# A change to a kernel

A Trainium2 kernel in raw Bass. Each change is traced through the code before it is run; then its result is given, and at the end why.

## The inputs

From the reference program:

~~~python
kernel_name = 'mk_gnn_preln_d4_gnn_r16_55f4eb'
~~~

The reference program's inputs, by name, type and shape:

~~~text
x: float32 [6250, 128]
src: int32 [200000]
dst: int32 [200000]
L0_gnn_W: float32 [128, 128]
L0_gnn_b: float32 [128]
L1_gnn_W: float32 [128, 128]
L1_gnn_b: float32 [128]
L2_gnn_W_in: float32 [128, 128]
L2_gnn_b_in: float32 [128]
L2_gnn_W_out: float32 [128, 128]
L2_gnn_b_out: float32 [128]
L2_gnn_w_ih: float32 [384, 256]
L2_gnn_w_hh: float32 [384, 128]
L2_gnn_b_ih: float32 [384]
L2_gnn_b_hh: float32 [384]
L3_gnn_W1: float32 [128, 128]
L3_gnn_a1_src: float32 [4, 32]
L3_gnn_a1_dst: float32 [4, 32]
L3_gnn_b1: float32 [128]
L3_gnn_g1: float32 [128]
L3_gnn_beta1: float32 [128]
L3_gnn_W2: float32 [128, 128]
L3_gnn_a2_src: float32 [4, 32]
L3_gnn_a2_dst: float32 [4, 32]
L3_gnn_b2: float32 [128]
L3_gnn_g2: float32 [128]
L3_gnn_beta2: float32 [128]
~~~

## The kernel

This version passes the check below. Parts that the changes do not touch are left out, as marked.

~~~python
import concourse.bass as bass
from concourse import mybir
from contextlib import ExitStack
def gnn_kernel(nc, a, out, stop_after=9):
    f32, bf16 = mybir.dt.float32, mybir.dt.bfloat16
    i32, u32, i16, u16 = mybir.dt.int32, mybir.dt.uint32, mybir.dt.int16, mybir.dt.uint16
    ALU, ACT, AX = mybir.AluOpType, mybir.ActivationFunctionType, mybir.AxisListType
    ds = bass.ds
    P = 128
    N, D = a["x"].shape
    E = a["src"].shape[0]
    NB = -(-N // P)
    NP = NB * P
    TAIL = N - (NB - 1) * P
    H, FH = a["L3_gnn_a1_src"].shape
    EPS = 1e-5
    SLOPE = 0.2
    RW = D + H
    G = 8
    HALVES = 2
    TILES = -(-E // P)
    STEPS = -(-(TILES + NB - 1) // (G * HALVES)) * G * HALVES
    TILES = STEPS - NB + 1
    GROUPS = STEPS // G
    ROWS = TILES * P
    EP = 125
    EC = E // EP
    assert EP * EC == E and EC % (2 * G) == 0
    CH = -(-TILES // P)
    NO_KEY = 20000
    FAR = -1.0e30
    MG = 7
    NMG = NB // MG
    assert MG * NMG == NB
    PER_BANK = 3
    def dram(name, shape, dt):
        return nc.dram_tensor(name, shape, dt, kind="Internal").ap()
    list_d = [dram(f"edge_list{l}", [ROWS, 2], i32) for l in range(2)]
    table_d = [dram(f"table{k}", [NP, RW], f32) for k in range(5)]
    spill_d = dram("gathered_rows", [GROUPS, P, G * RW], f32)
    ctx = ExitStack()
    with ctx:
        def sb(name, shape, dt):
            return ctx.enter_context(nc.sbuf_tensor(name, shape, dt))
        def sem(name):
            return ctx.enter_context(nc.semaphore(name))
        X = sb("X", [P, NB, D], f32)
        TAB = sb("TAB", [P, NB, RW], f32)
        ACC = sb("ACC", [P, NB, RW], f32)
        U = sb("U", [P, 2, NB * RW], f32)
        UA = U[:, 0, 0:NB * D].rearrange("p (b f) -> p b f", f=D)
        UB = U[:, 1, 0:NB * D].rearrange("p (b f) -> p b f", f=D)
        ACC2 = U[:, 1, :].rearrange("p (b f) -> p b f", f=RW)
        rows = sb("rows", [P, HALVES, G, RW], f32)
        onehot = sb("onehot", [P, HALVES, G, P], f32)
        far = onehot[:, :, :, :].rearrange("p h g d -> p h (g d)").bitcast(bf16)
        ohT = sb("ohT", [P, G, P], f32)
        other = [sb(f"other{l}", [P, STEPS], u16) for l in range(2)]
        rel_key = [sb(f"rel_key{l}", [P, STEPS + G], i16) for l in range(2)]
        block_of = [sb(f"block_of{l}", [1, STEPS + G], i32) for l in range(2)]
        idx_slot = sb("idx_slot", [P, HALVES, G], u32)
        rec_slot = sb("rec_slot", [EP, HALVES, G, 2], i32)
        first_tile = [sb(f"first_tile{l}", [1, NB], i32) for l in range(2)]
        dinv = sb("dinv", [P, NB], f32)
        stat = sb("stat", [P, 4, NB], f32)
        deg = sb("deg", [P, NB], f32)
        has = sb("has", [P, 2, NB], f32)
        inv = sb("inv", [P, 2, NB], f32)
        M = sb("M", [P, NB, H], f32)
        T2 = sb("T2", [P, NB, 2 * H], f32)
        wself = sb("wself", [P, NB, H], f32)
        wtmp = sb("wtmp", [P, NB, H], f32)
        small = sb("small", [P, HALVES, G, H], f32)
        small2 = sb("small2", [P, HALVES, G, H], f32)
        tmax = sb("tmax", [P, G, H], f32)
        iota_row = sb("iota_row", [P, P], f32)
        ident = sb("ident", [P, P], f32)
        below = sb("below", [P, P], f32)
        far_ident = sb("far_ident", [P, H, P], bf16)
        ones = sb("ones", [P, P], f32)
        pad_rec = sb("pad_rec", [(ROWS - E) // 8, 8, 2], i32)
        step_cnt = sb("step_cnt", [P, 2], f32)
        cnt = sb("cnt", [P, 4, NB], f32)
        cnt_i = sb("cnt_i", [P, NB], i32)
        W_names = ["L0_gnn_W", "L1_gnn_W", "L2_gnn_W_in", "L2_gnn_W_out", "L3_gnn_W1", "L3_gnn_W2"]
        Wt = sb("Wt", [P, len(W_names), D], f32)
        wih = sb("wih", [P, 2, 3 * D], f32)
# ... lines 88 to 92 left out
        def V(name):
            return vec[:, vec_names.index(name), :]
        def W(name):
            return Wt[:, W_names.index(name), :]
# ... lines 97 to 99 left out
                         .rearrange("p (k f) -> p k f", f=D) for t in range(2))
        a2 = sb("a2", [P, 2, D], f32)
        aT = sb("aT", [P, 2, D], f32)
        rz = sb("rz", [P, 2, D], f32)
        nn = sb("nn", [P, D], f32)
        gt = sb("gt", [P, D], f32)
        bn = ohT[:, 0:4, :]
        PS = ctx.enter_context(nc.psum_tensor("PS", [P, 8, 512], f32))
        s = {}
        for name in ["edges_loaded", "vec_loaded", "w_loaded", "x_loaded", "const_ready", "pad_ready", "pad_stored",
                     "counts_ready", "prefix_ready", "placed0", "placed1", "rec_copied", "rec_landed0", "rec_landed1",
                     "rec_issued", "scattered", "chunk_loaded", "chunk_split", "chunk_turned", "chunk_free",
                     "tables_ready", "idx_copied", "pool_turn", "rows_landed0", "rows_landed1", "rows_landed2", "rows_landed3",
                     "onehot_ready", "groups_done", "sums_used", "far_ready", "max_ready", "max_used", "spilled0",
                     "spilled1", "reload0", "reload1", "turned", "turn_copied", "expanded", "logits", "weights",
                     "weighted", "dve_chain", "var_ready", "sd_ready", "mm_src_ready", "stage_ready", "tr_done",
                     "stageT_ready", "mm_ready", "mm_used", "table_ready", "table_stored", "gru_src", "gru_stage",
                     "gru_tr", "gru_T", "gru_a", "gru_a2", "gru_a2T", "gru_aT", "gru_gates", "gru_rz", "gru_pre",
                     "gru_n", "gru_used", "bn_src", "bn_sum", "elu_src", "elu_exp", "self_logit", "self_w", "out_ready",
                     "out_stored", "act_turn", "dve_turn", "t2_ready", "deg_ready"]:
            s[name] = sem(name)
        block = ctx.enter_context(nc.Block())
        def need(eng, name, value):
            if not (isinstance(value, int) and value <= 0):
                eng.wait_ge(s[name], value)
        def pairs(eng, body, groups=GROUPS, peel_last=False):
            last = groups - HALVES if peel_last else groups
            for h in range(HALVES):
                body(h, h)
            with eng.Fori(HALVES, last - 1, HALVES) as g0:
                for h in range(HALVES):
                    body(g0 + h, h)
            for g in range(last, groups):
                body(g, g % HALVES)
        PASSES = [("deg", 0, None), ("agg", 0, 0), ("agg", 0, 1), ("agg", 0, 2), ("agg", 1, 2),
                  ("max", 0, 3), ("att", 0, None), ("max", 0, 4), ("att", 0, None)]
        PASSES = PASSES[0:{0: 1, 1: 2, 2: 3, 3: 5, 4: 7}.get(stop_after, 9)]
        gather_base = [GROUPS * sum(k in ("agg", "max") for k, _, _ in PASSES[:n]) for n in range(len(PASSES))]
        FIRST_MAX = 5
        max_base = [GROUPS * sum(k == "max" for k, _, _ in PASSES[:n]) for n in range(len(PASSES))]
        att_base = [GROUPS * sum(k == "att" for k, _, _ in PASSES[:n]) for n in range(len(PASSES))]
        def landed(n, g, h):
            return (g - h) * (16 * G // 2) + 16 * G * (landed_base(n) // 2 + 1)
        def landed_base(n):
            return gather_base[n] - (gather_base[FIRST_MAX] if n >= FIRST_MAX else 0)
        def landed_sem(n, h):
            return s[f"rows_landed{h + (2 if n >= FIRST_MAX else 0)}"]
        def spilled(n, g, h):
            return (g - h) * 8 + 16 * (max_base[n] // 2 + 1)
        def reloaded(n, g, h):
            return (g - h) * 8 + 16 * (att_base[n] // 2 + 1)
# ... lines 151 to 163 left out
        step_tab = U[:, 1, 2 * TILES:2 * TILES + STEPS + TILES]
        block_row = U[0:1, 0, 0:STEPS + TILES]
        zero_row = U[0:1, 0, STEPS + TILES:STEPS + 2 * TILES]
        def agg_slot(h, k):
            return PS[:, 3 * h + k // PER_BANK, (k % PER_BANK) * RW:(k % PER_BANK) * RW + RW]
        def exp_slot(k):
            return PS[:, 6, 2 * H * k:2 * H * (k + 1)]
        @block.sync
        def _(sp):
            for t, name in ((0, "src"), (1, "dst")):
                sp.dma_start((src_i, dst_i)[t],
                             a[name].rearrange("(p j) -> p j", p=EP)).then_inc(s["edges_loaded"], 16)
            for n, name in enumerate(vec_names):
                v = a[name]
                flat = v if len(v.shape) == 1 else v.rearrange("h f -> (h f)")
                sp.dma_start(vec[:, n, :], flat.partition_broadcast(P)).then_inc(s["vec_loaded"], 16)
            for n, name in enumerate(W_names):
                sp.dma_start(Wt[:, n, :], a[name]).then_inc(s["w_loaded"], 16)
            sp.dma_start(wih[:, :, :], a["L2_gnn_w_ih"].rearrange("(t p) n -> p t n", p=P)).then_inc(s["w_loaded"], 16)
            sp.dma_start(whh[:, :], a["L2_gnn_w_hh"]).then_inc(s["w_loaded"], 16)
            sp.dma_start(gru_b[:, 0, :], a["L2_gnn_b_ih"].rearrange("(o n) -> o n", o=1)).then_inc(s["w_loaded"], 16)
            sp.dma_start(gru_b[:, 1, :], a["L2_gnn_b_hh"].rearrange("(o n) -> o n", o=1)).then_inc(s["w_loaded"], 16)
            sp.wait_ge(s["pad_ready"], 3)
            sp.dma_start(X[:, 0:NB - 1, :], a["x"][0:(NB - 1) * P, :].rearrange("(b p) f -> p b f", p=P))\
              .then_inc(s["x_loaded"], 16)
            sp.dma_start(X[0:TAIL, NB - 1, :], a["x"][(NB - 1) * P:N, :]).then_inc(s["x_loaded"], 16)
            for l in range(2):
                sp.dma_start(list_d[l][E:ROWS, :].rearrange("(p j) x -> p j x", j=8), pad_rec[:, :, :])\
                  .then_inc(s["pad_stored"], 16)
            for l in range(2):
                sp.wait_ge(s["scattered"], l + 1)
                sp.wait_ge(s["pad_stored"], 32)
                sp.wait_ge(s["chunk_free"], l + 1)
                full = (CH - 1) * P * P
                sp.dma_start(chunk[:, 0:CH - 1, :],
                             list_d[l][0:full, :].rearrange("(c q e) x -> q c (e x)", q=P, e=P))\
                  .then_inc(s["chunk_loaded"], 16)
                sp.dma_start(chunk[0:TILES - (CH - 1) * P, CH - 1, :],
                             list_d[l][full:ROWS, :].rearrange("(q e) x -> q (e x)", e=P))\
                  .then_inc(s["chunk_loaded"], 16)
            def spill_at(g):
                return spill_d[g] if isinstance(g, int) else spill_d[ds(g, 1), :, :].rearrange("g p r -> (g p) r")
            for n, (kind, l, t) in enumerate(PASSES):
                if t is not None and l == 0:
                    sp.wait_ge(s["table_ready"], t + 1)
                    sp.dma_start(table_d[t].rearrange("(b p) f -> p b f", p=P), TAB[:, :, :])\
                      .then_inc(s["table_stored"], 16)
                if kind == "max":
                    def store(g, h):
                        sp.wait_ge(landed_sem(n, h), landed(n, g, h))
                        sp.dma_start(spill_at(g), rows[:, h, :, :].rearrange("p g r -> p (g r)"))\
                          .then_inc(s[f"spilled{h}"], 16)
                    pairs(sp, store)
                if kind == "att":
                    for h in range(HALVES):
                        sp.wait_ge(s[f"spilled{h}"], 8 * max_base[n])
                    def reload(g, h):
                        need(sp, "groups_done", n * GROUPS + g - 1)
                        sp.dma_start(rows[:, h, :, :].rearrange("p g r -> p (g r)"), spill_at(g))\
                          .then_inc(s[f"reload{h}"], 16)
                    pairs(sp, reload)
            sp.wait_ge(s["w_loaded"], 16 * (len(W_names) + 4))
            sp.wait_ge(s["out_ready"], 1)
            sp.dma_start(out[0:(NB - 1) * P, :].rearrange("(b p) f -> p b f", p=P), X[:, 0:NB - 1, :])\
              .then_inc(s["out_stored"], 16)
            sp.dma_start(out[(NB - 1) * P:N, :], X[0:TAIL, NB - 1, :]).then_inc(s["out_stored"], 16)
            sp.wait_ge(s["out_stored"], 32)
        @block.gpsimd
        def _(pool):
            g_ = nc.gpsimd
            g_.memset(X[:, NB - 1, :], 0.0).then_inc(s["pad_ready"], 1)
            g_.memset(pad_rec[:, :, 0:1], NO_KEY).then_inc(s["pad_ready"], 1)
            g_.memset(pad_rec[:, :, 1:2], 0).then_inc(s["pad_ready"], 1)
            g_.iota(iota_row[:, :], pattern=[[1, P]], base=0, channel_multiplier=0,
                    allow_small_or_imprecise_dtypes=True).then_inc(s["const_ready"], 1)
            g_.memset(ones[:, :], 1.0).then_inc(s["const_ready"], 1)
            g_.memset(ident[:, :], 0.0).then_inc(s["const_ready"], 1)
            g_.memset(below[:, :], 0.0).then_inc(s["const_ready"], 1)
            g_.memset(far_ident[:, :, :], 0.0).then_inc(s["const_ready"], 1)
            pool.wait_ge(s["const_ready"], 5)
            g_.affine_select(out=ident[:, :], in_=ident[:, :], compare_op=ALU.not_equal, fill=1.0, base=0,
                             pattern=[[-1, P]], channel_multiplier=1).then_inc(s["const_ready"], 1)
            g_.affine_select(out=below[:, :], in_=below[:, :], compare_op=ALU.is_ge, fill=1.0, base=0,
                             pattern=[[-1, P]], channel_multiplier=1).then_inc(s["const_ready"], 1)
            g_.affine_select(out=far_ident[:, :, :], in_=far_ident[:, :, :], compare_op=ALU.not_equal, fill=FAR,
                             base=0, pattern=[[0, H], [-1, P]], channel_multiplier=1).then_inc(s["const_ready"], 1)
            for l in range(2):
                pool.wait_ge(s[f"placed{l}"], 3)
                def scatter(g, h, l=l):
                    n_col = EC // G
                    if not (isinstance(g, int) and g + l * n_col < HALVES):
                        pool.wait_ge(s[f"rec_landed{h}"], (g - h) * 64 + l * n_col * 64)
                        pool.sem_inc(s["pool_turn"])
                    g_.tensor_copy(rec_slot[:, h, :, :], rec[l][:, ds(g * G, G), :]).then_inc(s["rec_copied"], 1)
                    g_.tensor_copy(idx_slot[0:EP, h, :], place[l][:, ds(g * G, G)]).then_inc(s["rec_copied"], 1)
                    pool.wait_ge(s["rec_copied"], g * 2 + (2 + l * n_col * 2))
                    pool.sem_inc(s["pool_turn"])
                    for k in range(G):
# ... lines 262 to 265 left out
                for h in range(HALVES):
                    pool.wait_ge(s[f"rec_landed{h}"], 64 * (EC // G) * (l + 1))
                pool.sem_inc(s["scattered"])
            for n, (kind, l, t) in enumerate(PASSES):
# ... lines 270 to 294 left out
        def _(act):
            c_ = nc.scalar
            sqrts = [0]
            def sqrt_of(ap):
                sqrts[0] += 1
                act.wait_ge(s["var_ready"], sqrts[0])
                c_.activation(ap, ap, ACT.Sqrt).then_inc(s["sd_ready"], 1)
            mms = [0]
            def dense_copies(src):
                n = mms[0]
                mms[0] += 1
                act.wait_ge(s["mm_src_ready"], n + 1)
                with act.Fori(0, NMG, 1) as g:
                    c_.activation(stage[:, :, :], src[:, ds(g * MG, MG), 0:D], ACT.Copy).then_inc(s["stage_ready"], 1)
                    act.wait_ge(s["tr_done"], g + (NMG * n + 1))
                    c_.activation(stageT[:, :, :].rearrange("p k f -> p (k f)"), PSf[:, 0:MG * D], ACT.Copy)\
                      .then_inc(s["stageT_ready"], 1)
# ... lines 312 to 322 left out
            sqrt_of(stat[:, 0, :])
            act.wait_ge(s["gru_src"], 1)
            with act.Fori(0, NB, 1) as b:
                c_.activation(stage[:, 0, :], TAB[:, ds(b, 1), 0:D], ACT.Copy).then_inc(s["gru_stage"], 1)
                c_.activation(stage[:, 1, :], ACC[:, ds(b, 1), 0:D], ACT.Copy).then_inc(s["gru_stage"], 1)
                c_.activation(stage[:, 2, :], ACC2[:, ds(b, 1), 0:D], ACT.Copy).then_inc(s["gru_stage"], 1)
                act.wait_ge(s["gru_tr"], b + 1)
                c_.activation(stageT[:, 0:3, :].rearrange("p k f -> p (k f)"), PS[:, 0, 0:3 * D], ACT.Copy)\
                  .then_inc(s["gru_T"], 1)
                act.wait_ge(s["gru_a2T"], b + 1)
                c_.activation(aT[:, :, :].rearrange("p k f -> p (k f)"), PS[:, 2, 0:2 * D], ACT.Copy)\
                  .then_inc(s["gru_aT"], 1)
                act.wait_ge(s["gru_gates"], b + 1)
                c_.activation(rz[:, :, :].rearrange("p k f -> p (k f)"), PS[:, 3, 0:2 * D], ACT.Sigmoid)\
                  .then_inc(s["gru_rz"], 1)
                act.wait_ge(s["gru_pre"], b + 1)
                c_.activation(nn[:, :], nn[:, :], ACT.Tanh).then_inc(s["gru_n"], 1)
            if stop_after < 4:
                return
            sqrt_of(stat[:, 0, :])
            atts = [n for n, (kind, _, _) in enumerate(PASSES) if kind == "att"]
            for j, n in enumerate(atts):
                dense_copies(UA)
                def turn(g):
                    act.wait_ge(s["turned"], g + (att_base[n] + 1))
                    if not (isinstance(g, int) and g + att_base[n] < 1):
                        act.wait_ge(s["expanded"], g + att_base[n])
                    c_.activation(ohT[:, :, :].rearrange("p k e -> p (k e)"), PSf[:, 6 * 512:6 * 512 + G * P], ACT.Copy)\
                      .then_inc(s["turn_copied"], 1)
                turn(0)
                def att(g, h):
                    act.wait_ge(s["logits"], g + (att_base[n] + 1))
                    c_.activation(rows[:, h, :, D:RW], small[:, h, :, :], ACT.Exp).then_inc(s["weights"], 1)
                    if not (isinstance(g, int) and g + 1 >= GROUPS):
                        turn(g + 1)
                pairs(act, att, peel_last=True)
                act.wait_ge(s["self_logit"], j + 1)
                c_.activation(wself[:, :, :], wtmp[:, :, :], ACT.Exp).then_inc(s["self_w"], 1)
                sqrt_of(bn[:, 2, :])
                act.wait_ge(s["elu_src"], j + 1)
                c_.activation(UB, UB, ACT.Exp).then_inc(s["elu_exp"], 1)
        @block.tensor
        def _(pe):
            t_ = nc.tensor
            pe.wait_ge(s["const_ready"], 8)
            for l in range(2):
                pe.wait_ge(s["counts_ready"], l + 1)
                t_.matmul(PS[0:EP, 0, 0:NB], ones[0:EP, 0:EP], cnt[0:EP, 0, :], start=True, stop=True)
                t_.matmul(PS[0:EP, 1, 0:NB], below[0:EP, 0:EP], cnt[0:EP, 0, :], start=True, stop=True)\
                  .then_inc(s["prefix_ready"], 1)
            def turn_tables(l):
                for x in range(2):
                    pe.wait_ge(s["chunk_split"], 4 * l + 2 * x + 2)
                    for c in range(CH):
                        n = min(P, TILES - c * P)
                        last = t_.transpose(PSf[:, c * P:c * P + n], split[0:n, c, :], ident[0:n, 0:n])
                    last.then_inc(s["chunk_turned"], 1)
            mms = [0]
            def dense(weight):
# ... lines 382 to 385 left out
                with pe.Fori(0, NMG, 1) as g:
                    pe.wait_ge(s["stage_ready"], g + (NMG * n + 1))
                    for k in range(MG):
                        last = t_.transpose(PSf[:, k * P:(k + 1) * P], stage[:, k, :], ident[:, :])
                    last.then_inc(s["tr_done"], 1)
                    pe.wait_ge(s["stageT_ready"], g + (NMG * n + 1))
                    pe.wait_ge(s["mm_used"], g + (NMG * n + 1))
                    for k in range(MG):
                        last = t_.matmul(PSf[:, 1024 + k * P:1024 + (k + 1) * P], stageT[:, k, :], weight,
                                         start=True, stop=True)
                    last.then_inc(s["mm_ready"], 1)
            def psum_free(n, g):
                need(pe, "sums_used", n * GROUPS if isinstance(g, int) and g < HALVES else g + (n * GROUPS - 1))
            def sum_pass(n, kind, l):
                def body(g, h):
                    pe.wait_ge(s["onehot_ready"], g + (n * GROUPS + 1))
                    if kind == "agg":
                        pe.wait_ge(landed_sem(n, h), landed(n, g, h))
                    psum_free(n, g)
                    for k in range(G):
                        if kind == "agg":
                            last = t_.matmul(agg_slot(h, k), onehot[:, h, k, :], rows[:, h, k, :], start=True, stop=True)
                        else:
                            last = t_.matmul(agg_slot(h, k)[:, 0:1], onehot[:, h, k, :], ones[:, 0:1],
                                             start=True, stop=True)
                    last.then_inc(s["groups_done"], 1)
                pairs(pe, body)
            def max_pass(n):
                def body(g, h):
                    pe.wait_ge(s["onehot_ready"], g + (n * GROUPS + 1))
                    pe.wait_ge(landed_sem(n, h), landed(n, g, h))
                    if isinstance(g, int) and g == 0:
                        psum_free(n, g)
                    for k in range(G):
                        if not (isinstance(g, int) and g + max_base[n] < 1):
                            pe.wait_ge(s["max_used"], g * G + ((max_base[n] - 1) * G + k + 1))
                        t_.matmul(PS[:, k, :], far[:, h, k * P:(k + 1) * P],
                                  far_ident[:, :, :].rearrange("p h e -> p (h e)"), start=True, stop=False)
                        for hd in range(H):
                            last = t_.matmul(PS[:, k, hd * P:(hd + 1) * P],
                                             rows[:, h, k, D + hd:D + hd + 1].broadcast_to([P, P]), ident[:, :],
                                             start=False, stop=(hd == H - 1))
                        last.then_inc(s["max_ready"], 1)
                    pe.wait_ge(s["max_ready"], g * G + (max_base[n] + 1) * G)
                    pe.sem_inc(s["groups_done"])
                pairs(pe, body)
            def att_pass(n):
                regs = [pe.alloc_register(f"pe_block{k}_{n}") for k in range(G)]
                def expand(g, h):
                    if isinstance(g, int) and g == 0:
                        psum_free(n, 0)
                    pe.wait_ge(s["onehot_ready"], g + (n * GROUPS + 1))
                    if not (isinstance(g, int) and g + att_base[n] < 1):
                        pe.wait_ge(s["logits"], g + att_base[n])
                    for k in range(G):
                        last = t_.transpose(PSf[:, 6 * 512 + k * P:6 * 512 + (k + 1) * P], onehot[:, h, k, :],
                                            ident[:, :])
                    last.then_inc(s["turned"], 1)
                    pe.load(regs, block_of[0][0:1, ds(g * G, G)])
                    blocks = [pe.snap(r, min_val=0, max_val=NB - 1) for r in regs]
                    pe.wait_ge(s["turn_copied"], g + (att_base[n] + 1))
                    for k in range(G):
                        last = t_.matmul(exp_slot(k), ohT[:, k, :], T2[:, ds(blocks[k], 1), :],
                                         start=True, stop=True)
                    last.then_inc(s["expanded"], 1)
                pe.wait_ge(s["t2_ready"], att_base[n] // GROUPS + 1)
                expand(0, 0)
                def body(g, h):
                    if not (isinstance(g, int) and g + 1 >= GROUPS):
                        expand(g + 1, 1 - h)
                    pe.wait_ge(s["weighted"], g + (att_base[n] + 1))
                    psum_free(n, g)
                    for k in range(G):
                        last = t_.matmul(agg_slot(h, k), onehot[:, h, k, :], rows[:, h, k, :], start=True, stop=True)
                    last.then_inc(s["groups_done"], 1)
                pairs(pe, body, peel_last=True)
            def column_sums(view, n):
                pe.wait_ge(s["bn_src"], n)
                flat = view.rearrange("p b f -> p (b f)")
                for c in range((NB - 1) // 4):
                    t_.matmul(PS[:, 6, :], ones[:, :], flat[:, c * 512:(c + 1) * 512], start=(c == 0), stop=False)
                t_.matmul(PS[:, 6, 0:D], ones[0:TAIL, :], view[0:TAIL, NB - 1, :], start=False, stop=True)\
                  .then_inc(s["bn_sum"], 1)
# ... lines 469 to 514 left out
        def _(dve):
            v_ = nc.vector
            chained = [0]
            def link(ins):
                chained[0] += 1
                ins.then_inc(s["dve_chain"], 1)
                dve.wait_ge(s["dve_chain"], chained[0])
            def looped(i, per):
                count = [0]
                start = chained[0]
                def link_in(ins):
                    count[0] += 1
                    assert count[0] <= per
                    ins.then_inc(s["dve_chain"], 1)
                    dve.wait_ge(s["dve_chain"], i * per + (start + count[0]))
                return link_in
            tick = dict(placed=0, var=0, mm=0, table=0)
            def place_list(l, key, oth):
                turn_i = mask.bitcast(i32)
                link(v_.tensor_scalar(turn_i, key, 7, None, ALU.arith_shift_right))
                link(v_.tensor_copy(key_block, turn_i))
                v_.tensor_copy(rec[l][:, :, 0], key).then_inc(s[f"placed{l}"], 1)
                v_.tensor_copy(rec[l][:, :, 1], oth).then_inc(s[f"placed{l}"], 1)
                with dve.Fori(0, NB, 1) as b:
                    lk = looped(b, 1)
                    lk(v_.tensor_scalar(mask, key_block, iota_row[0:EP, ds(b, 1)], 0.0, ALU.is_equal, ALU.add,
                                        accum_out=cnt[0:EP, 0, ds(b, 1)]))
                chained[0] += NB
                link(v_.memset(pos, -1.0))
                dve.sem_inc(s["counts_ready"])
                dve.wait_ge(s["prefix_ready"], l + 1)
                total, upto, start = (cnt[0:EP, t, :] for t in (1, 2, 3))
                link(v_.tensor_copy(total, PS[0:EP, 0, 0:NB]))
                link(v_.tensor_tensor_scan(upto, total, total, 0.0, ALU.add, ALU.max))
                link(v_.tensor_tensor(start, upto, total, ALU.subtract))
                link(v_.tensor_copy(cnt_i[0:1, :], start[0:1, :]))
                link(v_.tensor_scalar(first_tile[l][:, :], cnt_i[0:1, :], 7, None, ALU.arith_shift_right))
                link(v_.tensor_tensor(start, start, PS[0:EP, 1, 0:NB], ALU.add))
                with dve.Fori(0, NB, 1) as b:
                    lk = looped(b, 4)
                    lk(v_.tensor_scalar(mask, key_block, iota_row[0:EP, ds(b, 1)], None, ALU.is_equal))
                    lk(v_.tensor_tensor_scan(scan, mask, mask, cnt[0:EP, 3, ds(b, 1)], ALU.add, ALU.max))
                    lk(v_.tensor_tensor(prod, mask, scan, ALU.mult))
                    lk(v_.tensor_tensor(pos, pos, prod, ALU.add))
                chained[0] += 4 * NB
                v_.tensor_copy(place[l], pos).then_inc(s[f"placed{l}"], 1)
                dve.wait_ge(s[f"placed{l}"], 3)
# ... lines 562 to 596 left out
            def over_nodes(v):
                return v.unsqueeze(1).broadcast_to([P, NB, D])
            def over_features(st):
                return st.unsqueeze(2).broadcast_to([P, NB, D])
# ... lines 601 to 624 left out
            regs = [dve.alloc_register(f"dve_block{k}") for k in range(G)]
            def blocks_of(l, g):
                dve.sem_inc(s["dve_turn"])
                dve.load(regs, block_of[l][0:1, ds(g * G, G)])
                return [dve.snap(r, min_val=0, max_val=NB - 1) for r in regs]
            def make_onehot(n, l, g, h, op=ALU.is_equal):
                need(dve, "groups_done", n * GROUPS + g - 1 if isinstance(g, int) else g + (n * GROUPS - 1))
                out = onehot[:, h, :, :] if op == ALU.is_equal else \
                    far[:, h, 0:G * P].rearrange("p (g d) -> p g d", d=P)
                v_.tensor_tensor(out, iota_row[:, :].unsqueeze(1).broadcast_to([P, G, P]),
                                 rel_key[l][:, ds(g * G, G)].unsqueeze(2).broadcast_to([P, G, P]), op)\
                  .then_inc(s["onehot_ready"], 1)
            def add_sums(n, l, g, h, acc, width, lk):
                dve.wait_ge(s["groups_done"], g + (n * GROUPS + 1))
                for k, b in enumerate(blocks_of(l, g)):
                    if width == 1:
                        lk(v_.tensor_tensor(acc[:, ds(b, 1)], acc[:, ds(b, 1)], agg_slot(h, k)[:, 0:1], ALU.add))
                    else:
                        lk(v_.tensor_tensor(acc[:, ds(b, 1), :], acc[:, ds(b, 1), :], agg_slot(h, k).unsqueeze(1),
                                            ALU.add))
                dve.sem_inc(s["sums_used"])
            def sum_pass(n, l, acc, width=RW):
                def body(g, h):
                    make_onehot(n, l, g, h)
                    add_sums(n, l, g, h, acc, width, looped(g, G))
                pairs(dve, body)
                chained[0] += GROUPS * G
            def max_pass(n):
                def body(g, h):
                    make_onehot(n, 0, g, h, ALU.not_equal)
                    for k in range(G):
                        dve.wait_ge(s["max_ready"], g * G + (max_base[n] * G + k + 1))
                        v_.tensor_reduce(tmax[:, k, :], PS[:, k, :].rearrange("p (h e) -> p h e", e=P), AX.X, ALU.max)\
                          .then_inc(s["max_used"], 1)
                    dve.wait_ge(s["max_used"], g * G + (max_base[n] + 1) * G)
                    lk = looped(g, G)
                    for k, b in enumerate(blocks_of(0, g)):
                        lk(v_.tensor_tensor(M[:, ds(b, 1), :], M[:, ds(b, 1), :], tmax[:, k, :].unsqueeze(1), ALU.max))
                    dve.sem_inc(s["sums_used"])
                pairs(dve, body)
                chained[0] += GROUPS * G
            def att_pass(n):
                PER = 3 + G
                make_onehot(n, 0, 0, 0)
                def body(g, h):
                    if not (isinstance(g, int) and g + 1 >= GROUPS):
                        make_onehot(n, 0, g + 1, 1 - h)
                    first = looped(g, PER)
                    terms = PS[:, 6, 0:2 * H * G].rearrange("p (g t) -> p g t", t=2 * H)
                    dve.wait_ge(s["expanded"], g + (att_base[n] + 1))
                    dve.wait_ge(s[f"reload{h}"], reloaded(n, g, h))
                    first(v_.tensor_tensor(small[:, h, :, :], rows[:, h, :, D:RW], terms[:, :, 0:H], ALU.add))
                    first(v_.scalar_tensor_tensor(small2[:, h, :, :], small[:, h, :, :], SLOPE, small[:, h, :, :],
                                                  ALU.mult, ALU.max))
                    first(v_.tensor_tensor(small[:, h, :, :], small2[:, h, :, :], terms[:, :, H:2 * H], ALU.subtract))
                    dve.sem_inc(s["logits"])
                    if isinstance(g, int) and g == 0:
                        dve.sem_inc(s["dve_chain"], G)
                    else:
                        add_sums(n, 0, g - 1, 1 - h, ACC, RW, first)
                    dve.wait_ge(s["weights"], g + (att_base[n] + 1))
                    feats = rows[:, h, :, 0:D].rearrange("p g (h f) -> p g h f", f=FH)
                    v_.tensor_tensor(feats, feats, rows[:, h, :, D:RW].unsqueeze(3).broadcast_to([P, G, H, FH]),
                                     ALU.mult).then_inc(s["weighted"], 1)
                pairs(dve, body, peel_last=True)
                chained[0] += GROUPS * PER
                add_sums(n, 0, GROUPS - 1, (GROUPS - 1) % HALVES, ACC, RW, link)
            dve.wait_ge(s["const_ready"], 8)
            dve.wait_ge(s["edges_loaded"], 32)
            dve.sem_inc(s["mm_used"])
            place_list(0, dst_i, src_i)
            place_list(1, src_i, dst_i)
            dve.sem_inc(s["chunk_free"])
            step_tables(0)
# ... lines 699 to 704 left out
            def finish():
                dve.sem_inc(s["out_ready"])
            if stop_after < 1:
                link(v_.tensor_tensor(X[:, :, :], UA, over_features(deg[:, :]), ALU.add))
                return finish()
            link(v_.tensor_scalar(dinv[:, :], deg[:, :], 1.0, None, ALU.add))
            sqrt_by_act()
            link(v_.reciprocal(stat[:, 2, :], dinv[:, :]))
            link(v_.tensor_copy(dinv[:, :], stat[:, 2, :]))
            dve.wait_ge(s["scattered"], 2)
            link(v_.memset(TAB[:, :, D:RW], 1.0))
            def scaled(ps, blk):
                return v_.tensor_tensor(TAB[:, blk, 0:D], ps, dinv[:, blk].unsqueeze(2).broadcast_to([P, MG, D]),
                                        ALU.mult)
            dense_results(scaled)
            dve.sem_inc(s["table_ready"])
            step_tables(1)
# ... lines 722 to 774 left out
            for j in range(layers):
                p = f"L3_gnn_"
                dense_results(lambda ps, blk: v_.tensor_copy(TAB[:, blk, 0:D], ps))
                heads = UA.rearrange("p b (h f) -> p b h f", f=FH)
                link(v_.tensor_tensor(UA, TAB[:, :, 0:D], over_nodes(V(f"{p}a{j + 1}_src")), ALU.mult))
                link(v_.tensor_reduce(TAB[:, :, D:RW], heads, AX.X, ALU.add))
                dve.sem_inc(s["table_ready"])
                link(v_.tensor_tensor(UA, TAB[:, :, 0:D], over_nodes(V(f"{p}a{j + 1}_dst")), ALU.mult))
                link(v_.tensor_reduce(T2[:, :, 0:H], heads, AX.X, ALU.add))
                link(v_.memset(M[:, :, :], FAR))
                max_pass(5 + 2 * j)
                link(v_.tensor_tensor(M[:, :, :], M[:, :, :], TAB[:, :, D:RW], ALU.max))
                link(v_.tensor_tensor(M[:, :, :], M[:, :, :], T2[:, :, 0:H], ALU.add))
                link(v_.scalar_tensor_tensor(T2[:, :, H:2 * H], M[:, :, :], SLOPE, M[:, :, :], ALU.mult, ALU.max))
                link(v_.memset(ACC[:, :, :], 0.0))
                dve.sem_inc(s["t2_ready"])
                att_pass(6 + 2 * j)
                link(v_.tensor_tensor(wtmp[:, :, :], TAB[:, :, D:RW], T2[:, :, 0:H], ALU.add))
                link(v_.scalar_tensor_tensor(wself[:, :, :], wtmp[:, :, :], SLOPE, wtmp[:, :, :], ALU.mult, ALU.max))
                link(v_.tensor_tensor(wtmp[:, :, :], wself[:, :, :], T2[:, :, H:2 * H], ALU.subtract))
                dve.sem_inc(s["self_logit"])
# ... lines 796 to 826 left out
_INS = ["x", "src", "dst", "L0_gnn_W", "L0_gnn_b", "L1_gnn_W", "L1_gnn_b", "L2_gnn_W_in", "L2_gnn_b_in",
# ... lines 828 to 830 left out
_TRANSPOSED = {"L1_gnn_W", "L2_gnn_W_in", "L2_gnn_W_out", "L2_gnn_w_ih", "L2_gnn_w_hh"}
def kernel(**inputs):
# ... lines 833 to 838 left out
    for name in _INS:
# ... lines 840 to 842 left out
        aps[name] = nc.dram_tensor(f"in_{name}_dram", a.shape, _mybir.dt.from_np(a.dtype), kind="ExternalInput").ap()
    out = nc.dram_tensor("out_dram", aps["x"].shape, _mybir.dt.float32, kind="ExternalOutput").ap()
# ... lines 845 to 847 left out
~~~

## The check

Each version is built for the chip and then run in the instruction-level simulator with its race detector on. The run must end, and the outputs must be finite and agree with the reference within bounds. A version can fail by a data race, a semaphore race, a deadlock, NaN or inf, wrong values, a read of memory that it has not written, or a refusal by the build. The simulator fills memory that was never written with NaN and refuses most reads of bytes that still belong to an earlier tile.

## Change 1, to the kernel above

~~~diff
--- before.py
+++ after.py
@@ -15,7 +15,9 @@
     H, FH = a["L3_gnn_a1_src"].shape
     EPS = 1e-5
     SLOPE = 0.2
+    SPLIT = 3
     RW = D + H
+    RT = RW + SPLIT * H // 2
     G = 8
     HALVES = 2
     TILES = -(-E // P)
@@ -33,11 +35,12 @@
     NMG = NB // MG
     assert MG * NMG == NB
     PER_BANK = 3
+    MAXB = 4
     def dram(name, shape, dt):
         return nc.dram_tensor(name, shape, dt, kind="Internal").ap()
     list_d = [dram(f"edge_list{l}", [ROWS, 2], i32) for l in range(2)]
-    table_d = [dram(f"table{k}", [NP, RW], f32) for k in range(5)]
-    spill_d = dram("gathered_rows", [GROUPS, P, G * RW], f32)
+    table_d = [dram(f"table{k}", [NP, RT], f32) for k in range(5)]
+    spill_d = dram("gathered_rows", [GROUPS, P, G * RT], f32)
     ctx = ExitStack()
     with ctx:
         def sb(name, shape, dt):
@@ -45,16 +48,16 @@
         def sem(name):
             return ctx.enter_context(nc.semaphore(name))
         X = sb("X", [P, NB, D], f32)
-        TAB = sb("TAB", [P, NB, RW], f32)
+        TAB = sb("TAB", [P, NB, RT], f32)
         ACC = sb("ACC", [P, NB, RW], f32)
         U = sb("U", [P, 2, NB * RW], f32)
         UA = U[:, 0, 0:NB * D].rearrange("p (b f) -> p b f", f=D)
         UB = U[:, 1, 0:NB * D].rearrange("p (b f) -> p b f", f=D)
         ACC2 = U[:, 1, :].rearrange("p (b f) -> p b f", f=RW)
-        rows = sb("rows", [P, HALVES, G, RW], f32)
+        rows = sb("rows", [P, HALVES, G, RT], f32)
         onehot = sb("onehot", [P, HALVES, G, P], f32)
         far = onehot[:, :, :, :].rearrange("p h g d -> p h (g d)").bitcast(bf16)
-        ohT = sb("ohT", [P, G, P], f32)
+        ohT = sb("ohT", [P, G, P], bf16)
         other = [sb(f"other{l}", [P, STEPS], u16) for l in range(2)]
         rel_key = [sb(f"rel_key{l}", [P, STEPS + G], i16) for l in range(2)]
         block_of = [sb(f"block_of{l}", [1, STEPS + G], i32) for l in range(2)]
@@ -68,6 +71,9 @@
         inv = sb("inv", [P, 2, NB], f32)
         M = sb("M", [P, NB, H], f32)
         T2 = sb("T2", [P, NB, 2 * H], f32)
+        T2s = U[:, 1, 0:NB * SPLIT * H].bitcast(bf16).rearrange("p (b s t) -> p b s t", s=SPLIT, t=2 * H)
+        headT = U[0:SPLIT, 0, 0:G * H * P // 2].bitcast(bf16).rearrange("p (q r) -> p q r", q=G // 2)
+        terms = sb("terms", [P, G, 2 * H], f32)
         wself = sb("wself", [P, NB, H], f32)
         wtmp = sb("wtmp", [P, NB, H], f32)
         small = sb("small", [P, HALVES, G, H], f32)
@@ -78,6 +84,8 @@
         below = sb("below", [P, P], f32)
         far_ident = sb("far_ident", [P, H, P], bf16)
         ones = sb("ones", [P, P], f32)
+        ones_b = sb("ones_b", [SPLIT, P], bf16)
+        ident_b = sb("ident_b", [P, P], bf16)
         pad_rec = sb("pad_rec", [(ROWS - E) // 8, 8, 2], i32)
         step_cnt = sb("step_cnt", [P, 2], f32)
         cnt = sb("cnt", [P, 4, NB], f32)
@@ -103,7 +111,7 @@
         rz = sb("rz", [P, 2, D], f32)
         nn = sb("nn", [P, D], f32)
         gt = sb("gt", [P, D], f32)
-        bn = ohT[:, 0:4, :]
+        bn = ohT[:, :, :].rearrange("p g d -> p (g d)").bitcast(f32).rearrange("p (g d) -> p g d", d=P)
         PS = ctx.enter_context(nc.psum_tensor("PS", [P, 8, 512], f32))
         s = {}
         for name in ["edges_loaded", "vec_loaded", "w_loaded", "x_loaded", "const_ready", "pad_ready", "pad_stored",
@@ -111,7 +119,7 @@
                      "rec_issued", "scattered", "chunk_loaded", "chunk_split", "chunk_turned", "chunk_free",
                      "tables_ready", "idx_copied", "pool_turn", "rows_landed0", "rows_landed1", "rows_landed2", "rows_landed3",
                      "onehot_ready", "groups_done", "sums_used", "far_ready", "max_ready", "max_used", "spilled0",
-                     "spilled1", "reload0", "reload1", "turned", "turn_copied", "expanded", "logits", "weights",
+                     "spilled1", "reload0", "reload1", "turned", "turn_copied", "heads_turned", "heads_copied", "expanded", "logits", "weights",
                      "weighted", "dve_chain", "var_ready", "sd_ready", "mm_src_ready", "stage_ready", "tr_done",
                      "stageT_ready", "mm_ready", "mm_used", "table_ready", "table_stored", "gru_src", "gru_stage",
                      "gru_tr", "gru_T", "gru_a", "gru_a2", "gru_a2T", "gru_aT", "gru_gates", "gru_rz", "gru_pre",
@@ -167,7 +175,7 @@
         def agg_slot(h, k):
             return PS[:, 3 * h + k // PER_BANK, (k % PER_BANK) * RW:(k % PER_BANK) * RW + RW]
         def exp_slot(k):
-            return PS[:, 6, 2 * H * k:2 * H * (k + 1)]
+            return PS[:, 6, 2 * H * SPLIT * k:2 * H * SPLIT * (k + 1)]
         @block.sync
         def _(sp):
             for t, name in ((0, "src"), (1, "dst")):
@@ -240,7 +248,11 @@
             g_.memset(ident[:, :], 0.0).then_inc(s["const_ready"], 1)
             g_.memset(below[:, :], 0.0).then_inc(s["const_ready"], 1)
             g_.memset(far_ident[:, :, :], 0.0).then_inc(s["const_ready"], 1)
-            pool.wait_ge(s["const_ready"], 5)
+            g_.memset(ones_b[:, :], 1.0).then_inc(s["const_ready"], 1)
+            g_.memset(ident_b[:, :], 0.0).then_inc(s["const_ready"], 1)
+            pool.wait_ge(s["const_ready"], 7)
+            g_.affine_select(out=ident_b[:, :], in_=ident_b[:, :], compare_op=ALU.not_equal, fill=1.0, base=0,
+                             pattern=[[-1, P]], channel_multiplier=1).then_inc(s["const_ready"], 1)
             g_.affine_select(out=ident[:, :], in_=ident[:, :], compare_op=ALU.not_equal, fill=1.0, base=0,
                              pattern=[[-1, P]], channel_multiplier=1).then_inc(s["const_ready"], 1)
             g_.affine_select(out=below[:, :], in_=below[:, :], compare_op=ALU.is_ge, fill=1.0, base=0,
@@ -343,6 +355,12 @@
             atts = [n for n, (kind, _, _) in enumerate(PASSES) if kind == "att"]
             for j, n in enumerate(atts):
                 dense_copies(UA)
+                def copy_heads(g, h):
+                    for q in range(G // 2):
+                        act.wait_ge(s["heads_turned"], g * (G // 2) + (max_base[n - 1] * (G // 2) + q + 1))
+                        c_.activation(headT[:, q, :], PS[0:SPLIT, MAXB + q, :].bitcast(bf16), ACT.Copy)\
+                          .then_inc(s["heads_copied"], 1)
+                pairs(act, copy_heads)
                 def turn(g):
                     act.wait_ge(s["turned"], g + (att_base[n] + 1))
                     if not (isinstance(g, int) and g + att_base[n] < 1):
@@ -364,7 +382,7 @@
         @block.tensor
         def _(pe):
             t_ = nc.tensor
-            pe.wait_ge(s["const_ready"], 8)
+            pe.wait_ge(s["const_ready"], 11)
             for l in range(2):
                 pe.wait_ge(s["counts_ready"], l + 1)
                 t_.matmul(PS[0:EP, 0, 0:NB], ones[0:EP, 0:EP], cnt[0:EP, 0, :], start=True, stop=True)
@@ -404,31 +422,44 @@
                     psum_free(n, g)
                     for k in range(G):
                         if kind == "agg":
-                            last = t_.matmul(agg_slot(h, k), onehot[:, h, k, :], rows[:, h, k, :], start=True, stop=True)
+                            last = t_.matmul(agg_slot(h, k), onehot[:, h, k, :], rows[:, h, k, 0:RW], start=True, stop=True)
                         else:
                             last = t_.matmul(agg_slot(h, k)[:, 0:1], onehot[:, h, k, :], ones[:, 0:1],
                                              start=True, stop=True)
                     last.then_inc(s["groups_done"], 1)
                 pairs(pe, body)
             def max_pass(n):
+                mb = max_base[n]
+                def turn_heads(g, h):
+                    pe.wait_ge(landed_sem(n, h), landed(n, g, h))
+                    for q in range(G // 2):
+                        bank = PS[0:SPLIT, MAXB + q, :].bitcast(bf16)
+                        for k in range(2):
+                            parts = rows[:, h, 2 * q + k, RW:RT].bitcast(bf16).rearrange("p (s t) -> p t s", t=H)
+                            for hd in range(H):
+                                c = (k * H + hd) * P
+                                last = t_.transpose(bank[:, c:c + P], parts[:, hd, :], ident_b[:, :])
+                        last.then_inc(s["heads_turned"], 1)
                 def body(g, h):
-                    pe.wait_ge(s["onehot_ready"], g + (n * GROUPS + 1))
-                    pe.wait_ge(landed_sem(n, h), landed(n, g, h))
                     if isinstance(g, int) and g == 0:
                         psum_free(n, g)
+                        turn_heads(g, h)
+                    pe.wait_ge(s["onehot_ready"], g + (n * GROUPS + 1))
                     for k in range(G):
-                        if not (isinstance(g, int) and g + max_base[n] < 1):
-                            pe.wait_ge(s["max_used"], g * G + ((max_base[n] - 1) * G + k + 1))
-                        t_.matmul(PS[:, k, :], far[:, h, k * P:(k + 1) * P],
+                        if not (isinstance(g, int) and g * G + k + mb * G < MAXB):
+                            pe.wait_ge(s["max_used"], g * G + (mb * G + k + 1 - MAXB))
+                        t_.matmul(PS[:, k % MAXB, :], far[:, h, k * P:(k + 1) * P],
                                   far_ident[:, :, :].rearrange("p h e -> p (h e)"), start=True, stop=False)
-                        for hd in range(H):
-                            last = t_.matmul(PS[:, k, hd * P:(hd + 1) * P],
-                                             rows[:, h, k, D + hd:D + hd + 1].broadcast_to([P, P]), ident[:, :],
-                                             start=False, stop=(hd == H - 1))
-                        last.then_inc(s["max_ready"], 1)
-                    pe.wait_ge(s["max_ready"], g * G + (max_base[n] + 1) * G)
+                        if k % 2 == 0:
+                            pe.wait_ge(s["heads_copied"], g * (G // 2) + (mb * (G // 2) + k // 2 + 1))
+                        t_.matmul(PS[:, k % MAXB, :], ones_b[:, :],
+                                  headT[:, k // 2, (k % 2) * H * P:(k % 2 + 1) * H * P],
+                                  start=False, stop=True).then_inc(s["max_ready"], 1)
+                    if not (isinstance(g, int) and g + 1 >= GROUPS):
+                        turn_heads(g + 1, 1 - h)
+                    pe.wait_ge(s["max_ready"], g * G + (mb + 1) * G)
                     pe.sem_inc(s["groups_done"])
-                pairs(pe, body)
+                pairs(pe, body, peel_last=True)
             def att_pass(n):
                 regs = [pe.alloc_register(f"pe_block{k}_{n}") for k in range(G)]
                 def expand(g, h):
@@ -445,7 +476,7 @@
                     blocks = [pe.snap(r, min_val=0, max_val=NB - 1) for r in regs]
                     pe.wait_ge(s["turn_copied"], g + (att_base[n] + 1))
                     for k in range(G):
-                        last = t_.matmul(exp_slot(k), ohT[:, k, :], T2[:, ds(blocks[k], 1), :],
+                        last = t_.matmul(exp_slot(k), ohT[:, k, :], T2s[:, ds(blocks[k], 1), :, :].rearrange("p b s t -> p (b s t)"),
                                          start=True, stop=True)
                     last.then_inc(s["expanded"], 1)
                 pe.wait_ge(s["t2_ready"], att_base[n] // GROUPS + 1)
@@ -456,7 +487,7 @@
                     pe.wait_ge(s["weighted"], g + (att_base[n] + 1))
                     psum_free(n, g)
                     for k in range(G):
-                        last = t_.matmul(agg_slot(h, k), onehot[:, h, k, :], rows[:, h, k, :], start=True, stop=True)
+                        last = t_.matmul(agg_slot(h, k), onehot[:, h, k, :], rows[:, h, k, 0:RW], start=True, stop=True)
                     last.then_inc(s["groups_done"], 1)
                 pairs(pe, body, peel_last=True)
             def column_sums(view, n):
@@ -644,34 +675,48 @@
                                             ALU.add))
                 dve.sem_inc(s["sums_used"])
             def sum_pass(n, l, acc, width=RW):
+                make_onehot(n, l, 0, 0)
                 def body(g, h):
-                    make_onehot(n, l, g, h)
+                    if not (isinstance(g, int) and g + 1 >= GROUPS):
+                        make_onehot(n, l, g + 1, 1 - h)
                     add_sums(n, l, g, h, acc, width, looped(g, G))
-                pairs(dve, body)
+                pairs(dve, body, peel_last=True)
                 chained[0] += GROUPS * G
             def max_pass(n):
+                make_onehot(n, 0, 0, 0, ALU.not_equal)
                 def body(g, h):
-                    make_onehot(n, 0, g, h, ALU.not_equal)
+                    if not (isinstance(g, int) and g + 1 >= GROUPS):
+                        make_onehot(n, 0, g + 1, 1 - h, ALU.not_equal)
+                    blocks = blocks_of(0, g)
                     for k in range(G):
                         dve.wait_ge(s["max_ready"], g * G + (max_base[n] * G + k + 1))
-                        v_.tensor_reduce(tmax[:, k, :], PS[:, k, :].rearrange("p (h e) -> p h e", e=P), AX.X, ALU.max)\
+                        v_.tensor_reduce(tmax[:, k, :], PS[:, k % MAXB, :].rearrange("p (h e) -> p h e", e=P), AX.X, ALU.max)\
                           .then_inc(s["max_used"], 1)
+                    lk = looped(g, G)
                     dve.wait_ge(s["max_used"], g * G + (max_base[n] + 1) * G)
-                    lk = looped(g, G)
-                    for k, b in enumerate(blocks_of(0, g)):
+                    for k, b in enumerate(blocks):
                         lk(v_.tensor_tensor(M[:, ds(b, 1), :], M[:, ds(b, 1), :], tmax[:, k, :].unsqueeze(1), ALU.max))
                     dve.sem_inc(s["sums_used"])
-                pairs(dve, body)
+                pairs(dve, body, peel_last=True)
                 chained[0] += GROUPS * G
+            def split_parts(parts, value, rest, work):
+                link(v_.tensor_copy(parts[0], value))
+                link(v_.tensor_copy(work, parts[0]))
+                link(v_.tensor_tensor(rest, value, work, ALU.subtract))
+                link(v_.tensor_copy(parts[1], rest))
+                link(v_.tensor_copy(work, parts[1]))
+                link(v_.tensor_tensor(rest, rest, work, ALU.subtract))
+                link(v_.tensor_copy(parts[2], rest))
             def att_pass(n):
-                PER = 3 + G
+                PER = 4 + G
                 make_onehot(n, 0, 0, 0)
                 def body(g, h):
                     if not (isinstance(g, int) and g + 1 >= GROUPS):
                         make_onehot(n, 0, g + 1, 1 - h)
                     first = looped(g, PER)
-                    terms = PS[:, 6, 0:2 * H * G].rearrange("p (g t) -> p g t", t=2 * H)
                     dve.wait_ge(s["expanded"], g + (att_base[n] + 1))
+                    first(v_.tensor_reduce(terms[:, :, :], PS[:, 6, 0:2 * H * G * SPLIT]
+                                           .rearrange("p (g s t) -> p g t s", s=SPLIT, t=2 * H), AX.X, ALU.add))
                     dve.wait_ge(s[f"reload{h}"], reloaded(n, g, h))
                     first(v_.tensor_tensor(small[:, h, :, :], rows[:, h, :, D:RW], terms[:, :, 0:H], ALU.add))
                     first(v_.scalar_tensor_tensor(small2[:, h, :, :], small[:, h, :, :], SLOPE, small[:, h, :, :],
@@ -689,7 +734,7 @@
                 pairs(dve, body, peel_last=True)
                 chained[0] += GROUPS * PER
                 add_sums(n, 0, GROUPS - 1, (GROUPS - 1) % HALVES, ACC, RW, link)
-            dve.wait_ge(s["const_ready"], 8)
+            dve.wait_ge(s["const_ready"], 11)
             dve.wait_ge(s["edges_loaded"], 32)
             dve.sem_inc(s["mm_used"])
             place_list(0, dst_i, src_i)
@@ -712,7 +757,7 @@
             link(v_.reciprocal(stat[:, 2, :], dinv[:, :]))
             link(v_.tensor_copy(dinv[:, :], stat[:, 2, :]))
             dve.wait_ge(s["scattered"], 2)
-            link(v_.memset(TAB[:, :, D:RW], 1.0))
+            link(v_.memset(TAB[:, :, D:RT], 1.0))
             def scaled(ps, blk):
                 return v_.tensor_tensor(TAB[:, blk, 0:D], ps, dinv[:, blk].unsqueeze(2).broadcast_to([P, MG, D]),
                                         ALU.mult)
@@ -778,6 +823,8 @@
                 heads = UA.rearrange("p b (h f) -> p b h f", f=FH)
                 link(v_.tensor_tensor(UA, TAB[:, :, 0:D], over_nodes(V(f"{p}a{j + 1}_src")), ALU.mult))
                 link(v_.tensor_reduce(TAB[:, :, D:RW], heads, AX.X, ALU.add))
+                head_parts = TAB[:, :, RW:RT].bitcast(bf16).rearrange("p b (s t) -> p s b t", t=H)
+                split_parts([head_parts[:, t] for t in range(SPLIT)], TAB[:, :, D:RW], wtmp[:, :, :], wself[:, :, :])
                 dve.sem_inc(s["table_ready"])
                 link(v_.tensor_tensor(UA, TAB[:, :, 0:D], over_nodes(V(f"{p}a{j + 1}_dst")), ALU.mult))
                 link(v_.tensor_reduce(T2[:, :, 0:H], heads, AX.X, ALU.add))
@@ -786,6 +833,8 @@
                 link(v_.tensor_tensor(M[:, :, :], M[:, :, :], TAB[:, :, D:RW], ALU.max))
                 link(v_.tensor_tensor(M[:, :, :], M[:, :, :], T2[:, :, 0:H], ALU.add))
                 link(v_.scalar_tensor_tensor(T2[:, :, H:2 * H], M[:, :, :], SLOPE, M[:, :, :], ALU.mult, ALU.max))
+                split_parts([T2s[:, :, t, :] for t in range(SPLIT)], T2[:, :, :],
+                            UA[:, :, 0:2 * H], UA[:, :, 2 * H:4 * H])
                 link(v_.memset(ACC[:, :, :], 0.0))
                 dve.sem_inc(s["t2_ready"])
                 att_pass(6 + 2 * j)
~~~

### Trace

1. The hunks, in order.
- `SPLIT = 3`, `RT = RW + SPLIT * H // 2`: with H = 4 and D = 128, RW = 132 and RT = 138. `MAXB = 4`.
- `table_d`, `spill_d`, `TAB` and `rows` widen to RT.
- `ohT` becomes bf16. `bn` becomes its f32 view.
- New views `T2s` (in U plane 1) and `headT` (U partitions 0-2, plane 0). New tensors `terms`, `ones_b`, `ident_b`.
- New semaphores `heads_turned`, `heads_copied`.
- `exp_slot` becomes 24 columns in bank 6.
- Pool gains two memsets and one select. The `const_ready` waits become 7 and 11.
- ACT gains `copy_heads` before `turn(0)`.
- PE: `rows[..., 0:RW]`, a new `max_pass` with `turn_heads`, and `expand` reading `T2s`.
- DVE: one-hots made one group ahead in `sum_pass` and `max_pass`, `blocks_of` moved up, `split_parts`, and PER = 4 + G with a reduce into `terms`.
- DVE: TAB memset D:RT, and the head and T2 splits in the layer loop.

2. Do the constant counts add up? Memsets and iota: iota_row, ones, ident, below, far_ident, ones_b, ident_b = 7, matching `wait_ge(s["const_ready"], 7)`. Four selects bring 11, matching PE and DVE. The Pool selects follow the wait, so cross-core staleness is covered.

3. Shapes.
- `ohT` holds 8*128 bf16 = 512 f32, so `bn` is [P, 4, 128] as before.
- `headT` spans 8*4*128/2 = 2048 f32 = 4096 bf16, giving q = 4 and r = 1024. One PSUM bank seen as bf16 also has 1024 elements.
- `parts` is 12 bf16 viewed as t, s. `parts[:, hd, :]` is [128, 3], and its transpose is [3, 128] in bf16, the input dtype, with even contiguous runs. This is a legal form.
- `ones_b` [3, 128] against `headT` [3, 512] gives a [128, 512] fp32 bank. It accumulates onto the `far` matmul that opened the same bank with start=True. The sum of three bf16 parts restores the value closely.
- `exp_slot(7)` ends at 192 columns, inside bank 6. The `terms` reduce reads (g s t) as g t s, matching the `T2s` layout (b s t).

4. Max accumulator banks 0-3. With mb = 0 and g = 0, k = 0..3 skip the wait. k = 4 waits `max_used` >= 1, which is the reduce of bank 0. For g = 1, k = 0, the wait is 8 + 1 - 4 = 5, the reduce of k = 4, again bank 0. In the second max pass mb = GROUPS, and k = 0 waits mb*8 - 3. DVE reads `PS[:, k % MAXB, :]` after `max_ready` k+1. Write and read of a bank alternate under semaphores.

5. Head banks 4-7. `turn_heads(g)` gives four increments, and ACT copy q waits g*4 + q + 1. PE waits `heads_copied` for all four q before `turn_heads(g + 1)` rewrites those banks. Can ACT's copy for g+1 overwrite `headT` while the matmuls of g read it? ACT needs `heads_turned` of g+1, posted by transposes behind those matmuls on PE. The Trainium skill's tensor engine page states that MATMULs start and complete in program order, so the reads are finished.

6. Does the one-group lookahead deadlock? In DVE body g, `make_onehot(g + 1)` waits `groups_done` >= n*GROUPS + g, so group g-1 is done. PE body g-1 posts it after its eight sums and after `turn_heads(g)`. The sums need `max_used` from DVE body g-1, which comes earlier. `turn_heads(g)` needs only the landing of g. The printed lines show no cycle; the waits of the gather are left out. The last group skips both lookaheads. In `sum_pass` the half being rewritten belonged to g-1, which is covered by the same wait.

7. DVE chain. `att_pass` uses one reduce, three ops and G sums = 4 + G = PER. At g = 0 the `sem_inc(..., G)` stands in for the missing sums. `logits` rises after bank 6 is reduced, and the next transposes into banks 6-7 wait on it.

8. `headT` shares bytes with `UA`, so who else touches U plane 0 around the start of a max pass? DVE issues, in order:
- `dve.sem_inc(s["table_ready"])`
- `link(v_.tensor_tensor(UA, TAB[:, :, 0:D], over_nodes(...a_dst)...))`
- `link(v_.tensor_reduce(T2[:, :, 0:H], heads, AX.X, ALU.add))`, where `heads` is UA
- the M memset, then `make_onehot(n, 0, 0, 0, ...)`.

The write and the read of UA both come after `table_ready` and before the first `onehot_ready` of the pass.

9. What holds ACT's first write of `headT`? ACT waits only for `heads_turned`. PE's body at g = 0 runs `psum_free(n, g)` and then `turn_heads(g, h)`, and only afterwards `pe.wait_ge(s["onehot_ready"], ...)`. For n = 5, `psum_free` asks `sums_used` >= 5*GROUPS, which is complete before the layer starts. `turn_heads` asks for the landing of gather group 0. That follows from the table store, whose wait is `table_ready` >= 4, incremented before the UA product. ACT's own earlier waits belong to `dense_copies`, also earlier.

10. Does a later link close this? `heads_copied` orders PE after ACT, not ACT after DVE. The `onehot_ready` wait guards the `far` matmuls but comes behind the transposes whose increment releases ACT. Thus ACT's `c_.activation(headT[:, 0, :], ...)` on U[0:3, 0, 0:512] is unordered with DVE's write of UA and its read through `heads`. The gather body is left out, so a further wait there cannot be seen; the store and PE lines give none. In time, the table store and gather may outlast the two DVE passes, but that is duration and not a dependency. Layer 2 (n = 7) has the same pattern.

11. Remaining places. The DVE scratch `UA[:, :, 0:2 * H]` after the max pass is ordered: the last `max_ready` follows PE's `headT` reads, which follow `heads_copied`. `T2s` in plane 1 is written before `t2_ready`, and PE waits for that. `wtmp` and `wself` were last used by ACT under `self_w`, whose DVE wait is in a left-out part. SBUF growth is small: about 24 B per block for TAB plus roughly 1.1 KiB, less 2 KiB from `ohT`.

12. Weighing. Banks, counts, shapes and split arithmetic close. What remains is the alias of `headT` with `UA` at the first group of each max pass, where ACT can write before DVE has produced and consumed the dst product. A detector that follows semaphores should report this first, at pass 5. A schedule that overlaps would also spoil T2. The forecast is a data race; the reservation is the unseen gather lines.

Verdict before the run: it fails with a data race (chance of passing: 22 in 100).

### Result

The version failed with a data race.

~~~text
RaceCondition: Single-core race (core 0)
WRITE(U) without proper synchronization with prior op READ(U) which is DVE instruction #10602, but this WRITE is only synchronized with DVE instructions through #10600.
Prior Instruction I-8388 : DVE TensorReduce wait:S[dve_chain]>=9556 out=[dt.float32@T2_set:[[392, 128], [8, 49], [1, 4]]] in=[dt.float32@U_set:[[12936, 128], [32, 196], [1, 32]]] op=AluOpType.add axis=AxisListType.X  update:S[dve_chain]++1
Current Instruction I-1660 : ACT Activation wait:S[heads_turned]>=1 out=[dt.bfloat16@U_set:[[25872, 3], [1, 1024]]] in=[dt.bfloat16@PS_set+4096:[[8192, 3], [1, 1024]], 0, 1, 0] func=ActivationFunctionType.Copy  update:S[heads_copied]++1
~~~

## Trying a fix

Steps 9 and 10 found this: the DVE TensorReduce #10602 reads `U` as `heads`, while ACT's write I-1660 waits only for `heads_turned` >= 1 and reaches DVE only through #10600. PE must pass `onehot_ready` before its first `turn_heads`; this orders both layers.

~~~diff
--- before.py
+++ after.py
@@ -444,4 +444,5 @@
                     if isinstance(g, int) and g == 0:
                         psum_free(n, g)
+                        pe.wait_ge(s["onehot_ready"], n * GROUPS + 1)
                         turn_heads(g, h)
                     pe.wait_ge(s["onehot_ready"], g + (n * GROUPS + 1))
~~~

The reduce is linked before the one-hot of group 0, so its completion now reaches ACT through `onehot_ready`, PE's transposes and `heads_turned`. That one-hot needs only the previous pass's groups, so the new wait closes no cycle, and no count changes. Later writes of `headT` follow in PE order. The remaining risk is a second fault behind this one, in the left-out gather or in the new bf16 PSUM copies. Chance of passing: 82 in 100.

The patched version passed the check.

The run confirms that `onehot_ready` before the first `turn_heads` closes the reported race and that no deadlock follows; the patched version was not run on a chip. It cures the fault. It gives up the overlap of group 0's transposes, which touch no byte of U, with DVE's last work on `UA`. A wait in ACT for `onehot_ready` >= `(n - 1) * GROUPS + 1`, with ACT's own `n`, before `pairs(act, copy_heads)` would also order the write by the printed lines.

## Why change 1 failed

The deciding rule is in the code and the message: no semaphore led from DVE's last use of `UA` to ACT's first write of `headT`. The Trainium skill's architecture page calls unsynchronised access by independent engines a real hazard, so a chip could get a wrong `T2` or `headT` if ACT runs early; not run. Before change 1, ACT wrote no part of U in a max pass; PE read the heads from `rows`.

The trace in hindsight. The forecast was right, and steps 8 to 10 decided it. The message settles the doubt in step 10: the left-out gather lines add no wait that covers the reduce. Steps 6 and 10 rested partly on those lines, and step 11 left the wait on `self_w` open. The patched version passed, so the simulator met no deadlock from the lookahead and no further race. The clash at n = 7 was forecast but not shown by the message; the same added wait covers it.

To carry over. When a new buffer aliases scratch that another engine uses, follow the semaphores from that engine's last use to the new buffer's first write, and do not count a wait that stands behind the increment releasing the writer.
